# A change to a kernel

A Trainium2 kernel in raw Bass. Each change is traced through the code before it is run; then its result is given, and at the end why.

## The inputs

From the reference program:

~~~python
kernel_name = 'mk_decoder_postln_d1_seqx_r8_61fc00'
~~~

The reference program's inputs, by name, type and shape:

~~~text
x: float32 [4, 256, 256]
ctx_1024: float32 [4, 256, 128]
L0_attn_weight_qkv: float32 [3072, 256]
L0_attn_weight_proj: float32 [256, 2048]
L0_xattn_in_proj_w: float32 [256, 128]
L0_xattn_conv_w: float32 [256, 1, 4]
L0_xattn_conv_b: float32 [256]
L0_xattn_x_proj_w: float32 [40, 256]
L0_xattn_dt_proj_w: float32 [256, 8]
L0_xattn_dt_proj_b: float32 [256]
L0_xattn_A_log: float32 [256, 16]
L0_xattn_D: float32 [256]
L0_ffn_W_up: float32 [256, 256]
L0_ffn_W_down: float32 [256, 256]
L0_ffn_W_gate: float32 [8, 256]
L0_ffn_W_expert: float32 [256, 256]
~~~

## The kernel

This version passes the check below. Parts that the changes do not touch are left out, as marked.

~~~python
from contextlib import ExitStack
import concourse.bass as bass
from concourse import mybir
ALU = mybir.AluOpType
ACT = mybir.ActivationFunctionType
AX = mybir.AxisListType
F32 = mybir.dt.float32
F16 = mybir.dt.float16
BF16 = mybir.dt.bfloat16
I32 = mybir.dt.int32
P = 128
B, S, HID = 4, 256, 256
NH, NKV, D = 16, 4, 128
QPG = NH // NKV
GW = (QPG + 2) * D
NG = B * NKV
T = B * S
KT = HID // P
DM, NS, DC, DTR = 128, 16, 4, 8
DT = 256 // P
NE = 8
EPS = 1e-5
PE, ACTE, DVE, POOL = (mybir.EngineType.PE, mybir.EngineType.Activation, mybir.EngineType.DVE, mybir.EngineType.Pool)
LAG = 2
PE, ACTE, DVE, POOL = (mybir.EngineType.PE, mybir.EngineType.Activation, mybir.EngineType.DVE, mybir.EngineType.Pool)
PE, ACTE, DVE, POOL = (mybir.EngineType.PE, mybir.EngineType.Activation, mybir.EngineType.DVE, mybir.EngineType.Pool)
LAG = 2
W_SCALE = 64.0
QK_OUT = float(D) ** -0.25 / W_SCALE
V_OUT = 1.0 / 16.0
Y_OUT = 1.0 / 256.0
MASKED = -3.0e38
SMALL = 0.01
def batch_group(i):
    return (i // NKV, i % NKV) if isinstance(i, int) else ((i >> 2) & 3, i & 3)
def batch_group(i):
    return (i // NKV, i % NKV) if isinstance(i, int) else ((i >> 2) & 3, i & 3)
def decoder_kernel(nc, xT, x, wqkvT, wpT, ctxT, inT, conv_w, conv_b, xprojT, dtT, dt_b, A_log, D_skip,
                   upT, downT, gateT, expert, out):
    bc_rows = nc.dram_tensor("bc_rows", (2 * NS, T), F32, kind="Internal").ap()
    with ExitStack() as ctx:
        def sb(name, shape, dt=F32):
            return ctx.enter_context(nc.sbuf_tensor(name, shape, dt))
        def sem(name):
            return ctx.enter_context(nc.semaphore(name))
        xT_f = sb("xT_f", [P, KT, T])
        xT_hi = sb("xT_hi", [P, KT, T], F16)
        xT_lo = sb("xT_lo", [P, KT, T], F16)
        wqkv_f = sb("wqkv_f", [P, KT, NKV * GW])
        wqkv_hi = sb("wqkv_hi", [P, KT, NKV * GW], F16)
        wqkv_lo = sb("wqkv_lo", [P, KT, NKV * GW], F16)
        wp_f = sb("wp_f", [P, NH, HID])
        wp_hi = sb("wp_hi", [P, NH, HID], F16)
        wp_lo = sb("wp_lo", [P, NH, HID], F16)
        resid = sb("resid", [P, B * KT, HID])
        q_hi = sb("q_hi", [P, QPG * S], F16)
# ... lines 57 to 66 left out
        rsum = sb("rsum", [P, QPG, 2])
        ident = sb("ident", [P, P])
        ident_b = sb("ident_b", [P, P], BF16)
        mask_f = sb("mask_f", [P, P])
        mask_b = sb("mask_b", [P, P], BF16)
        in_w = sb("in_w", [P, 2 * P])
        cw = sb("cw", [P, DT, DC])
        cb = sb("cb", [P, DT])
        xp_w = sb("xp_w", [P, DT, DTR + 2 * NS])
        dt_w = sb("dt_w", [DTR, 2 * P])
        dtb = sb("dtb", [P, DT])
        a_mat = sb("a_mat", [P, DT, NS])
        d_col = sb("d_col", [P, DT])
        u = sb("u", [P, DT, T])
        dt = sb("dt", [P, DT, T])
        du = sb("du", [P, DT, T])
        y_acc = sb("y_acc", [P, DT, T])
        decay = sb("decay", [P, DT, T])
        drive = sb("drive", [P, DT, T])
        h_st = sb("h_st", [P, DT, B * (S + DC - 1)])
        b_row = sb("b_row", [P, T])
        c_row = sb("c_row", [P, T])
        xdbl = sb("xdbl", [DTR + 2 * NS, T])
        up_w = sb("up_w", [P, KT, HID])
        down_w = sb("down_w", [P, KT, HID])
        gate_w = sb("gate_w", [P, KT, NE])
        exp_w = sb("exp_w", [P, KT, HID])
        stats = sb("stats", [P, 2 * B, 6])
        mv = sb("mv", [P, 2 * B, 2])
        veps = sb("veps", [P, 2 * B])
        rstd = sb("rstd", [P, 2 * B])
        mhalf = sb("mhalf", [P, 2 * B])
        top = sb("top", [P, 2 * B, 8])
        top_d = sb("top_d", [P, 2 * B, 2])
        top_e = sb("top_e", [P, 2 * B, 2])
        top_s = sb("top_s", [P, 2 * B, 1])
        top_r = sb("top_r", [P, 2 * B, 1])
        rw = sb("rw", [P, 2 * B, 2])
        rw_sum = sb("rw_sum", [P, 2 * B, 1])
        ctx_sb = du[:, 0, :]
        x_pad = h_st[:].rearrange("p j (b l) -> p j b l", b=B)
        wq_flat = wqkv_f[:].rearrange("p k n -> p (k n)")
        z_silu = wq_flat[:, 0:2048].rearrange("p (t n) -> p t n", n=HID)
# ... lines 110 to 115 left out
        bank = [ctx.enter_context(nc.psum_tensor(f"bank{n}", [P, 512], F32)) for n in range(8)]
# ... lines 117 to 122 left out
        ctx_loaded, cw_loaded, scanw_loaded, late_loaded = sem("ctx_loaded"), sem("cw_loaded"), sem("scanw_loaded"), sem("late_loaded")
        bc_stored, b_loaded, c_loaded, out_stored = sem("bc_stored"), sem("b_loaded"), sem("c_loaded"), sem("out_stored")
        pad_zeroed, consts, consts_b = sem("pad_zeroed"), sem("consts"), sem("consts_b")
        x_hi_done, x_lo_done, x_rest_lo = sem("x_hi_done"), sem("x_lo_done"), sem("x_rest_lo")
# ... lines 127 to 138 left out
        proj_done, proj_added = sem("proj_done"), sem("proj_added")
        decay_ready, drive_ready, scan_done, hc_ready, acc_done = (sem("decay_ready"), sem("drive_ready"), sem("scan_done"),
                                                                   sem("hc_ready"), sem("acc_done"))
        st_done, mv_done, veps_done, rstd_done = sem("st_done"), sem("mv_done"), sem("veps_done"), sem("rstd_done")
        x1_ready, z_ready, gated_ready, gT_ready, res2_ready = (sem("x1_ready"), sem("z_ready"), sem("gated_ready"),
# ... lines 144 to 148 left out
        block = ctx.enter_context(nc.Block())
        def loop(engine, start, end):
            return nc.Fori(start, end, engines=[engine], hint_back_edge=True)
        @block.sync
        def _(sp):
# ... lines 154 to 158 left out
            sp.dma_start(in_w[:], inT).then_inc(ctx_loaded, 16)
            sp.dma_start(cw[:], conv_w.rearrange("(j p) k -> p j k", p=P)).then_inc(cw_loaded, 16)
            sp.dma_start(wqkv_f[:, :, GW:], wq_v[:, :, GW:]).then_inc(wq_loaded, 16)
            sp.dma_start(xp_w[:], xprojT.rearrange("(j p) n -> p j n", p=P)).then_inc(scanw_loaded, 16)
            sp.dma_start(dt_w[:], dtT).then_inc(scanw_loaded, 16)
            sp.dma_start(a_mat[:], A_log.rearrange("(j p) n -> p j n", p=P)).then_inc(scanw_loaded, 16)
            with nc.allow_non_contiguous_dma(reason="three short columns"):
                sp.dma_start(cb[:], conv_b.rearrange("(j p) -> p j", p=P)).then_inc(scanw_loaded, 16)
                sp.dma_start(dtb[:], dt_b.rearrange("(j p) -> p j", p=P)).then_inc(scanw_loaded, 16)
                sp.dma_start(d_col[:], D_skip.rearrange("(j p) -> p j", p=P)).then_inc(scanw_loaded, 16)
            sp.dma_start(wp_f[:], wpT.rearrange("(h p) n -> p h n", p=P)).then_inc(wp_loaded, 16)
            sp.dma_start(xT_f[:, :, S:], xT_v[:, :, S:]).then_inc(x_rest_loaded, 16)
            sp.dma_start(resid[:], x.rearrange("(t p) n -> p t n", p=P)).then_inc(late_loaded, 16)
            sp.dma_start(up_w[:], upT.rearrange("(k p) n -> p k n", p=P)).then_inc(late_loaded, 16)
            sp.dma_start(down_w[:], downT.rearrange("(k p) n -> p k n", p=P)).then_inc(late_loaded, 16)
            sp.dma_start(gate_w[:], gateT.rearrange("(k p) n -> p k n", p=P)).then_inc(late_loaded, 16)
            sp.dma_start(exp_w[:], expert.rearrange("(k p) n -> p k n", p=P)).then_inc(late_loaded, 16)
            sp.wait_ge(xdbl_done, 2)
            sp.dma_start(bc_rows, xdbl[DTR:, :]).then_inc(bc_stored, 16)
            sp.wait_ge(bc_stored, 16)
            sp.dma_start(b_row[:], bc_rows[0:1, :].broadcast_to((P, T))).then_inc(b_loaded, 16)
            sp.dma_start(c_row[:], bc_rows[NS:NS + 1, :].broadcast_to((P, T))).then_inc(c_loaded, 16)
            with sp.Fori(1, NS) as n:
                sp.wait_ge(drive_ready, 2 * n)
                sp.dma_start(b_row[:], bc_rows[bass.ds(n, 1), :].broadcast_to((P, T))).then_inc(b_loaded, 16)
                sp.wait_ge(hc_ready, 2 * n)
                sp.dma_start(c_row[:], bc_rows[bass.ds(n + NS, 1), :].broadcast_to((P, T))).then_inc(c_loaded, 16)
            out_v = out.rearrange("b (a p) n -> b p a n", p=P)
            for b in range(B):
                sp.wait_ge(y_ready, 2 * b + 2)
                sp.dma_start(out_v[b], res3[:, 2 * b:2 * b + 2, :]).then_inc(out_stored, 16)
            sp.wait_ge(out_stored, 16 * B)
        @block.tensor
        def _(pe):
            def products(o, lhs, rhs, start=True, stop=True, skip=False):
                n = len(lhs)
                for k in range(n):
                    (lh, ll), (rh, rl) = lhs[k], rhs[k]
                    pe.matmul(o, lh, rh, start=start and k == 0, stop=False, skip_group_check=skip)
                    pe.matmul(o, lh, rl, start=False, stop=False, skip_group_check=skip)
                    m = pe.matmul(o, ll, rh, start=False, stop=stop and k == n - 1, skip_group_check=skip)
                return m
            def wq(g, off):
                return [(wqkv_hi[:, k, bass.ds(g * GW + off, D)], wqkv_lo[:, k, bass.ds(g * GW + off, D)]) for k in range(KT)]
            def xt(at, n):
                return [(xT_hi[:, k, bass.ds(at, n)], xT_lo[:, k, bass.ds(at, n)]) for k in range(KT)]
            def q_unit(i, pair):
                b, g = batch_group(i)
                for n in range(2):
                    m = products(ps_qkv[:, n * S:(n + 1) * S], wq(g, (2 * pair + n) * D), xt(b * S, S))
                m.then_inc(qk_ready, 1)
            def k_unit(i):
                b, g = batch_group(i)
                products(ps_qkv[:, 0:S], wq(g, QPG * D), xt(b * S, S)).then_inc(qk_ready, 1)
            def v_unit(i):
                b, g = batch_group(i)
                for t in range(2):
                    m = products(ps_qkv[:, t * D:(t + 1) * D], xt(b * S + t * P, P), wq(g, (QPG + 1) * D))
                m.then_inc(v_ready, 1)
            def scores(i):
                pe.matmul(ps_s0, ident_b[:], mask_b[:].unsqueeze(1).broadcast_to((P, QPG, P)),
                          start=True, stop=False, skip_group_check=True)
                for h in range(QPG):
# ... lines 222 to 224 left out
                for pair in range(2):
                    o = ps_s1[pair]
                    pe.matmul(o[:, :, P:S], ident_b[:], mask_b[:].unsqueeze(1).broadcast_to((P, 2, P)),
                              start=True, stop=False, skip_group_check=True)
                    for n in range(2):
# ... lines 230 to 233 left out
            def transposes(i, h):
                k = 4 * i + h
                pe.wait_ge(probs_ready, k + 1)
                if not (isinstance(k, int) and k < 2):
                    pe.wait_ge(pt_out, k - 1)
                o = ps_pt[h % 2]
                pe.transpose(o[:, 0:P], e_sb[:, h, 0:P], ident[:])
                pe.transpose(o[:, P:2 * P], e_sb[:, h, P:2 * P], ident[:])
                pe.transpose(o[:, 2 * P:3 * P], e_sb[:, h, 2 * P:3 * P], ident[:]).then_inc(pt_ready, 1)
            def pv(i, h):
                k = 4 * i + h
                pe.wait_ge(pt_out, k + 1)
                if h % 2 == 0 and not (isinstance(k, int) and k == 0):
                    pe.wait_ge(o_lo_done, 2 * i + h // 2)
                o = ps_o[:, (h % 2) * S:(h % 2 + 1) * S]
                p_t = pt_sb[:, h % 2, :]
                pe.matmul(o, v_sb[:, 0, :], p_t[:, 0:S], start=True, stop=False, skip_group_check=True)
                pe.matmul(o[:, P:S], v_sb[:, 1, :], p_t[:, S:S + P], start=False, stop=True,
                          skip_group_check=True).then_inc(pv_done, 1)
            def project(i, pair):
                g = batch_group(i)[1]
                pe.wait_ge(o_lo_done, 2 * i + pair + 1)
                if pair == 0 and not (isinstance(i, int) and i == 0):
                    pe.wait_ge(proj_added, i)
                for n in range(2):
                    h = 2 * pair + n
                    w = [t[:, bass.ds(g * QPG + h, 1), :].rearrange("p a n -> p (a n)") for t in (wp_hi, wp_lo)]
                    for a in range(2):
                        m = products(ps_proj[:, a * HID:(a + 1) * HID],
                                     [(o_hi[:, h, a * P:(a + 1) * P], o_lo[:, h, a * P:(a + 1) * P])], [w],
                                     start=(h == 0 and a == 0), stop=(h == QPG - 1), skip=True)
                m.then_inc(proj_done, 1)
            def x_proj(c):
                for j in range(DT):
                    m = pe.matmul(ps_qkv[0:DTR + 2 * NS, :], xp_w[:, j, :], u[:, j, c * 512:(c + 1) * 512],
                                  start=j == 0, stop=j == DT - 1)
                m.then_inc(xp_done, 1)
            def dt_proj(j, c):
                pe.matmul(ps_qkv[:], dt_w[:, j * P:(j + 1) * P], xdbl[0:DTR, c * 512:(c + 1) * 512],
                          start=True, stop=True).then_inc(dtp_done, 1)
            pe.wait_ge(ctx_loaded, 32)
            for j in range(DT):
                for c in range(2):
                    pe.matmul(bank[4 + 2 * j + c][:], in_w[:, j * P:(j + 1) * P], ctx_sb[:, c * 512:(c + 1) * 512],
# ... lines 278 to 289 left out
            pe.wait_ge(pad_done, 4)
            def step(i, last=False, at=lambda place: None):
                transposes(i, 0)
                transposes(i, 1)
                pe.wait_ge(qkv_out, 4 * i + 4)
                at("q01")
                if not last:
                    q_unit(i + 1, 0)
                pv(i, 0)
                pv(i, 1)
                at("pv1")
                transposes(i, 2)
                transposes(i, 3)
                if not last:
                    pe.wait_ge(qkv_out, 4 * i + 5)
                    at("q23")
                    q_unit(i + 1, 1)
                at("pr01")
                project(i, 0)
                at("k")
                if not last:
                    pe.wait_ge(qkv_out, 4 * i + 6)
                    k_unit(i + 1)
                pv(i, 2)
                pv(i, 3)
                at("pv3")
                if not last:
                    pe.wait_ge(qkv_out, 4 * i + 7)
                    pe.wait_ge(exp_done, 4 * i + 4)
                    scores(i + 1)
                    at("v")
                    v_unit(i + 1)
                at("pr23")
                project(i, 1)
                at("end")
            def in_step0(place):
                if place == "q01":
                    pe.wait_ge(wq_lo_done, 2)
                elif place == "pr01":
                    pe.wait_ge(wp_lo_done, 1)
                elif place == "pr23":
                    pe.wait_ge(qkv_out, 8)
                    pe.wait_ge(scanw_loaded, 16 * 6)
                    pe.wait_ge(u_done, 2)
                    x_proj(0)
                elif place == "end":
                    pe.wait_ge(xdbl_done, 1)
                    x_proj(1)
            def in_step1(place):
                if place == "q01":
                    pe.wait_ge(wq_lo_done, 3)
                    pe.wait_ge(xdbl_done, 2)
                elif place == "pr01":
                    pe.wait_ge(wp_lo_done, 2)
                elif place == "pv1":
                    pe.wait_ge(qkv_out, 9)
                    dt_proj(0, 0)
                elif place == "q23":
                    pe.wait_ge(dt_out, 1)
                elif place == "k":
                    pe.wait_ge(qkv_out, 10)
                    dt_proj(0, 1)
                    pe.wait_ge(dt_out, 2)
                elif place == "pv3":
                    pe.wait_ge(qkv_out, 11)
                    dt_proj(1, 0)
                elif place == "v":
                    pe.wait_ge(dt_out, 3)
                elif place == "pr23":
                    pe.wait_ge(qkv_out, 12)
                    dt_proj(1, 1)
                elif place == "end":
                    pe.wait_ge(dt_out, 4)
                    pe.wait_ge(wq_lo_done, NKV)
                    pe.wait_ge(wp_lo_done, NKV)
                    pe.wait_ge(x_rest_lo, 2)
            step(0, at=in_step0)
            step(1, at=in_step1)
            with loop(PE, 2, NG - 1) as i:
                step(i)
            step(NG - 1, last=True)
            pe.wait_ge(late_loaded, 16 * 5)
            for b in range(B):
# ... lines 373 to 377 left out
                m.then_inc(gT_ready, 1)
            pe.wait_ge(proj_added, NG)
            for b in range(B):
                pe.wait_ge(x2_ready, 2 * b + 2)
# ... lines 382 to 398 left out
            for t in range(2 * B):
                o = bank[(5, 6, 7, 0, 1, 2)[t % 6]]
                pe.wait_ge(relu_done, t // 2 + 1 if t < 6 else B)
                if t == 3:
                    pe.wait_ge(relu_done, 3)
# ... lines 404 to 411 left out
        def _(act):
# ... lines 413 to 416 left out
            for c in range(2):
                for j in range(DT):
                    act.wait_ge(in_done, 2 * j + c + 1)
                    act.activation(x_pad[:, j, 2 * c:2 * c + 2, DC - 1:],
                                   bank[4 + 2 * j + c][:].rearrange("p (b l) -> p b l", b=2), ACT.Copy).then_inc(pad_done, 1)
            def qk_high(i, unit):
                act.wait_ge(qk_ready, 3 * i + unit + 1)
                o, n = ((q_hi[:, 0:512], 512), (q_hi[:, 512:1024], 512), (k_hi[:], 256))[unit]
                act.activation(o, ps_qkv[:, 0:n], ACT.Copy, scale=QK_OUT).then_inc(qk_hi, 1)
            def exps(i, h):
                act.wait_ge(max_done, 3 * i + 1)
                if not (isinstance(i, int) and i == 0):
                    act.wait_ge(pt_ready, 4 * i + h - 3)
                act.activation(e_sb[:, h, 0:P], ps_s0[:, h, :], ACT.Exp, bias=negmax[:, h:h + 1], accum_out=esum[:, h, 0:1])
                act.wait_ge(max_done, 3 * i + 2 + h // 2)
                act.activation(e_sb[:, h, P:], ps_s1[h // 2][:, h % 2, :], ACT.Exp, bias=negmax[:, QPG + h:QPG + h + 1],
                               accum_out=esum[:, h, 1:2]).then_inc(exp_done, 1)
            def pt_copy(i, h):
                k = 4 * i + h
                act.wait_ge(pt_ready, k + 1)
                if not (isinstance(k, int) and k < 2):
                    act.wait_ge(pv_done, k - 1)
                act.activation(pt_sb[:, h % 2, :], ps_pt[h % 2][:, 0:3 * P], ACT.Copy).then_inc(pt_out, 1)
            def o_high(i, pair):
                act.wait_ge(pv_done, 4 * i + 2 * pair + 2)
                if not (isinstance(i, int) and i == 0):
                    act.wait_ge(proj_done, 2 * i + pair - 1)
                act.activation(o_hi[:, 2 * pair:2 * pair + 2, :].rearrange("p h s -> p (h s)"), ps_o[:],
                               ACT.Copy).then_inc(o_hi_done, 1)
            def scan_decay(n, j):
                act.wait_ge(scan_done, 2 * n + j + 1)
                act.activation(decay[:, j, :].rearrange("p (b l) -> p b l", b=B)[:, :, 1:],
                               dt[:, j, :].rearrange("p (b l) -> p b l", b=B)[:, :, 1:], ACT.Exp,
                               scale=a_mat[:, j, bass.ds(n, 1)]).then_inc(decay_ready, 1)
            for unit in range(3):
                qk_high(0, unit)
            act.wait_ge(x_rest_loaded, 16)
            act.activation(xT_hi[:, :, S:], xT_f[:, :, S:], ACT.Copy).then_inc(x_hi_done, 1)
            for h in range(QPG):
                exps(0, h)
            def step(i, slot, last=False):
                pt_copy(i, 0)
                pt_copy(i, 1)
                if not last:
                    qk_high(i + 1, 0)
                o_high(i, 0)
                pt_copy(i, 2)
                pt_copy(i, 3)
                slot(0)
                if not last:
                    qk_high(i + 1, 1)
                slot(1)
                if not last:
                    qk_high(i + 1, 2)
                slot(2)
                o_high(i, 1)
                if not last:
                    for h in range(QPG):
                        exps(i + 1, h)
                slot(3)
            def in_step0(slot):
                if slot == 0:
                    act.wait_ge(scanw_loaded, 16 * 6)
                    act.activation(a_mat[:], a_mat[:], ACT.Exp).then_inc(a_exp, 1)
                if slot == 1:
                    act.wait_ge(conv0_done, DC)
                    act.activation(u[:, 0, :], decay[:, 0, :], ACT.Silu, bias=cb[:, 0:1]).then_inc(u_done, 1)
                    act.wait_ge(conv1_done, 2 * DC - 1)
                    act.activation(u[:, 1, :], decay[:, 1, :], ACT.Silu, bias=cb[:, 1:2]).then_inc(u_done, 1)
                if slot == 3:
                    for c in range(2):
                        act.wait_ge(xp_done, c + 1)
                        act.activation(xdbl[:, c * 512:(c + 1) * 512], ps_qkv[0:DTR + 2 * NS, :],
                                       ACT.Copy).then_inc(xdbl_done, 1)
            def dt_copy(j, c):
                act.wait_ge(dtp_done, 2 * j + c + 1)
                w = slice(c * 512, (c + 1) * 512)
                act.activation(decay[:, j, w], ps_qkv[:], ACT.Abs, bias=dtb[:, j:j + 1])
                act.activation(du[:, j, w], ps_qkv[:], ACT.Relu, bias=dtb[:, j:j + 1]).then_inc(dt_out, 1)
            def soft_log(j):
                act.wait_ge(dt_out, 2 * j + 2)
                act.activation(decay[:, j, :], decay[:, j, :], ACT.Exp, scale=-1.0).then_inc(sp_exp, 1)
                act.wait_ge(sp_exp, j + 1)
                act.activation(dt[:, j, :], decay[:, j, :], ACT.Ln, bias=1.0).then_inc(sp_ln, 1)
            def in_step1(slot):
                if slot == 0:
                    dt_copy(0, 0)
                if slot == 1:
                    dt_copy(0, 1)
                if slot == 2:
                    soft_log(0)
                if slot == 3:
                    dt_copy(1, 0)
                    dt_copy(1, 1)
                    soft_log(1)
            step(0, in_step0)
            step(1, in_step1)
            act.wait_ge(a_done, 1)
            act.wait_ge(dt_ready, 2)
            def scan_slots(n):
                return lambda slot: scan_decay(n, slot) if slot < DT else None
            with loop(ACTE, 2, NG - 1) as i:
                step(i, scan_slots(i - LAG))
            step(NG - 1, scan_slots(NG - 1 - LAG), last=True)
            for n in range(NS - LAG, NS):
                for j in range(DT):
                    scan_decay(n, j)
            for b in range(B):
                act.wait_ge(x1_ready, 2 * b + 2)
                act.activation(z_silu[:, 2 * b:2 * b + 2, :], resid[:, 2 * b:2 * b + 2, :], ACT.Silu).then_inc(z_ready, 1)
            for b in range(B):
                act.wait_ge(x2T_ps, b + 1)
                act.activation(x2T[:, :, b * S:(b + 1) * S], bank[4 + b][:].rearrange("p (k s) -> p k s", k=KT),
                               ACT.Copy).then_inc(x2T_ready, 1)
            for b in range(B):
                act.wait_ge(up_done, b + 1)
                act.activation(hidden[:, :, b * S:(b + 1) * S], bank[b][:].rearrange("p (k s) -> p k s", k=KT),
                               ACT.Relu).then_inc(relu_done, 1)
            for b in range(B):
                act.wait_ge(route, 7 * b + 3)
                act.activation(top_e[:, 2 * b:2 * b + 2, :], top_d[:, 2 * b:2 * b + 2, :], ACT.Exp).then_inc(route_exp, 1)
        @block.vector
        def _(dve):
            dve.wait_ge(x_hi_done, 1)
            dve.tensor_tensor(xT_lo[:, :, 0:S], xT_f[:, :, 0:S], xT_hi[:, :, 0:S], ALU.subtract).then_inc(x_lo_done, 1)
            def wq_low(g):
                dve.wait_ge(wq_hi_done, g + 1)
                w = slice(g * GW, (g + 1) * GW)
                dve.scalar_tensor_tensor(out=wqkv_lo[:, :, w], in0=wqkv_f[:, :, w], scalar=W_SCALE, in1=wqkv_hi[:, :, w],
                                         op0=ALU.mult, op1=ALU.subtract).then_inc(wq_lo_done, 1)
            def wp_low(g):
                dve.wait_ge(wp_hi_done, g + 1)
                w = slice(g * QPG, (g + 1) * QPG)
                dve.scalar_tensor_tensor(out=wp_lo[:, w, :], in0=wp_f[:, w, :], scalar=W_SCALE, in1=wp_hi[:, w, :],
                                         op0=ALU.mult, op1=ALU.subtract).then_inc(wp_lo_done, 1)
            def conv_tap(k):
                acc = decay[:, 0, :].rearrange("p (b l) -> p b l", b=B)
                if k == 0:
                    dve.wait_ge(cw_loaded, 16)
                    dve.wait_ge(pad_zeroed, 1)
                    dve.wait_ge(pad_done, 3)
                    dve.tensor_scalar(acc, x_pad[:, 0, :, 0:S], cw[:, 0, 0:1], None, ALU.mult).then_inc(conv0_done, 1)
                else:
                    dve.wait_ge(conv0_done, k)
                    dve.scalar_tensor_tensor(out=acc, in0=x_pad[:, 0, :, k:k + S], scalar=cw[:, 0, k:k + 1], in1=acc,
                                             op0=ALU.mult, op1=ALU.add).then_inc(conv0_done, 1)
            def qkv_low(i, unit):
                dve.wait_ge(qk_hi, 3 * i + unit + 1)
                o, hi, n = ((q_lo[:, 0:512], q_hi[:, 0:512], 512), (q_lo[:, 512:1024], q_hi[:, 512:1024], 512),
                            (k_lo[:], k_hi[:], 256))[unit]
                dve.scalar_tensor_tensor(out=o, in0=ps_qkv[:, 0:n], scalar=QK_OUT, in1=hi, op0=ALU.mult,
                                         op1=ALU.subtract).then_inc(qkv_out, 1)
            def v_copy(i):
                dve.wait_ge(v_ready, i + 1)
                dve.tensor_scalar(v_sb[:].rearrange("p t d -> p (t d)"), ps_qkv[:, 0:2 * D], V_OUT, None,
                                  ALU.mult).then_inc(qkv_out, 1)
            def row_max(i):
                for n, (o, ps) in enumerate(((negmax[:, 0:QPG], ps_s0), (negmax[:, QPG:QPG + 2], ps_s1[0]),
                                             (negmax[:, QPG + 2:], ps_s1[1]))):
                    dve.wait_ge(scores_ready, 3 * i + n + 1)
                    dve.tensor_reduce(o, ps, AX.X, ALU.max, negate=True).then_inc(max_done, 1)
            def normalise_probs(i, h):
                dve.wait_ge(exp_done, 4 * i + h + 1)
                dve.reciprocal(rsum[:, h, :], esum[:, h, :]).then_inc(rsum_ready, 1)
                dve.wait_ge(rsum_ready, 4 * i + h + 1)
                dve.tensor_scalar(e_sb[:, h, 0:P], e_sb[:, h, 0:P], rsum[:, h, 0:1], None, ALU.mult)
                dve.tensor_scalar(e_sb[:, h, P:], e_sb[:, h, P:], rsum[:, h, 1:2], None, ALU.mult).then_inc(probs_ready, 1)
            def add_projection(i):
                dve.wait_ge(proj_done, 2 * i + 2)
                if not (isinstance(i, int) and i == 0):
                    dve.wait_ge(proj_added, i)
                r = resid[:, bass.ds(batch_group(i)[0] * 2, 2), :].rearrange("p a n -> p (a n)")
                dve.scalar_tensor_tensor(out=r, in0=ps_proj[:], scalar=Y_OUT, in1=r, op0=ALU.mult,
                                         op1=ALU.add).then_inc(proj_added, 1)
            def o_low(i, pair):
                dve.wait_ge(o_hi_done, 2 * i + pair + 1)
                dve.tensor_tensor(o_lo[:, 2 * pair:2 * pair + 2, :].rearrange("p h s -> p (h s)"), ps_o[:],
                                  o_hi[:, 2 * pair:2 * pair + 2, :].rearrange("p h s -> p (h s)"),
                                  ALU.subtract).then_inc(o_lo_done, 1)
            def scan(n, j):
                m = 2 * n + j
                dve.wait_ge(decay_ready, m + 1)
                dve.wait_ge(drive_ready, m + 1)
                dve.wait_ge(acc_done, m + 1)
                dve.tensor_tensor_scan(h_st[:, j, 0:T], decay[:, j, :], drive[:, j, :], 0.0, ALU.mult,
                                       ALU.add).then_inc(scan_done, 1)
            def times_c(n, j):
                dve.wait_ge(scan_done, 2 * n + j + 3)
                dve.wait_ge(c_loaded, 16 * n + 16)
                dve.tensor_tensor(h_st[:, j, 0:T], h_st[:, j, 0:T], c_row[:], ALU.mult).then_inc(hc_ready, 1)
            wq_low(0)
            conv_tap(0)
            conv_tap(1)
            qkv_low(0, 0)
            conv_tap(2)
            qkv_low(0, 1)
            conv_tap(3)
            qkv_low(0, 2)
            wq_low(1)
            row_max(0)
            normalise_probs(0, 0)
            v_copy(0)
            normalise_probs(0, 1)
            def step(i, slot, last=False):
                normalise_probs(i, 2)
                normalise_probs(i, 3)
                slot(0)
                if not last:
                    qkv_low(i + 1, 0)
                if not (isinstance(i, int) and i == 0):
                    add_projection(i - 1)
                o_low(i, 0)
                slot(1)
                if not last:
                    qkv_low(i + 1, 1)
                slot(2)
                if not last:
                    qkv_low(i + 1, 2)
                o_low(i, 1)
                slot(3)
                if not last:
                    row_max(i + 1)
                    normalise_probs(i + 1, 0)
                    v_copy(i + 1)
                    normalise_probs(i + 1, 1)
            def series_of(j):
                e, r, small = decay[:, j, :], drive[:, j, :], h_st[:, j, 0:T]
                dve.wait_ge(sp_exp, j + 1)
                dve.tensor_scalar(r, e, 1.0 / 3.0, None, ALU.mult).then_inc(series, 1)
                dve.wait_ge(series, 4 * j + 1)
                dve.scalar_tensor_tensor(out=r, in0=r, scalar=-0.5, in1=e, op0=ALU.add, op1=ALU.mult).then_inc(series, 1)
                dve.wait_ge(series, 4 * j + 2)
                dve.scalar_tensor_tensor(out=r, in0=r, scalar=1.0, in1=e, op0=ALU.add, op1=ALU.mult).then_inc(series, 1)
                dve.tensor_scalar(small, e, SMALL, None, ALU.is_lt).then_inc(series, 1)
                dve.wait_ge(series, 4 * j + 4)
                dve.wait_ge(sp_ln, j + 1)
                dve.copy_predicated(dt[:, j, :], small.bitcast(I32), r).then_inc(dt_log, 1)
                dve.wait_ge(dt_log, j + 1)
                dve.tensor_tensor(dt[:, j, :], dt[:, j, :], du[:, j, :], ALU.add).then_inc(dt_ready, 1)
                dve.memset(decay[:, j, :].rearrange("p (b l) -> p b l", b=B)[:, :, 0:1], 0.0).then_inc(scan_done, 1)
            def in_step0(slot):
                if slot == 0:
                    dve.wait_ge(late_loaded, 16 * 5)
                    wp_low(0)
                if slot == 1:
                    wq_low(2)
                    dve.wait_ge(a_exp, 1)
                    dve.tensor_scalar(a_mat[:], a_mat[:], -1.0, None, ALU.mult).then_inc(a_done, 1)
                if slot == 2:
                    wp_low(1)
            def in_step1(slot):
                if slot == 0:
                    wq_low(3)
                if slot == 1:
                    wp_low(2)
                if slot == 2:
                    wp_low(3)
                if slot == 3:
                    series_of(0)
            def scan_slots(n):
                return lambda slot: (scan, times_c)[slot % 2](n, slot // 2)
            step(0, in_step0)
            step(1, in_step1)
            series_of(1)
            with loop(DVE, 2, NG - 1) as i:
                step(i, scan_slots(i - LAG))
            step(NG - 1, scan_slots(NG - 1 - LAG), last=True)
            add_projection(NG - 1)
            dve.wait_ge(proj_added, NG)
            for n in range(NS - LAG, NS):
                for slot in range(4):
                    scan_slots(n)(slot)
            def moments(buf, nth, ready=None, per=1):
                for t in range(2 * B):
                    if ready is not None:
                        dve.wait_ge(ready, (t // per) + 1)
                    dve.bn_stats(stats[:, t, :], buf[:, t, :]).then_inc(st_done, 1)
                    if t % 2:
                        dve.wait_ge(st_done, 8 * nth + t + 1)
                        for s in (t - 1, t):
                            dve.bn_aggr(mv[:, s, :], stats[:, s, :]).then_inc(mv_done, 1)
            def normalise(buf, nth, done):
                for t in range(2 * B):
                    dve.wait_ge(rstd_done, 4 * nth + t // 2 + 1)
                    dve.tensor_scalar(buf[:, t, :], buf[:, t, :], mv[:, t, 0:1], rstd[:, t:t + 1], ALU.subtract,
                                      ALU.mult).then_inc(done, 1)
            moments(resid, 0)
            normalise(resid, 0, x1_ready)
            dve.wait_ge(acc_done, 2 * NS + 2)
            for b in range(B):
                dve.wait_ge(z_ready, b + 1)
                dve.tensor_tensor(gated[:, 2 * b:2 * b + 2, :], y_acc[:, :, b * S:(b + 1) * S], z_silu[:, 2 * b:2 * b + 2, :],
                                  ALU.mult).then_inc(gated_ready, 1)
            dve.wait_ge(gated_ready, B)
            dve.wait_ge(x1_ready, 2 * B)
# ... lines 712 to 717 left out
            for b in range(B):
# ... lines 719 to 723 left out
                dve.wait_ge(route, n + 2)
                dve.tensor_tensor(top_d[:, two, :], top[:, two, 0:2], top[:, two, 0:1].broadcast_to((P, 2, 2)),
                                  ALU.subtract).then_inc(route, 1)
                dve.wait_ge(route_exp, b + 1)
# ... lines 728 to 730 left out
                dve.wait_ge(route, n + 5)
                dve.tensor_tensor(rw[:, two, :], top_e[:, two, :], top_r[:, two, :].broadcast_to((P, 2, 2)),
                                  ALU.mult).then_inc(route, 1)
                dve.wait_ge(route, n + 6)
                dve.tensor_tensor(rw_sum[:, two, :], rw[:, two, 0:1], rw[:, two, 1:2], ALU.add).then_inc(route, 1)
            dve.wait_ge(x2_ready, 2 * B)
            for t in range(2 * B):
# ... lines 738 to 740 left out
                dve.scalar_tensor_tensor(out=res3[:, t, :], in0=o[:, HID:], scalar=rw_sum[:, t, :], in1=res2[:, t, :],
                                         op0=ALU.mult, op1=ALU.add).then_inc(mix_done, 1)
                dve.wait_ge(mix_done, 2 * t + 1)
                dve.tensor_tensor(res3[:, t, :], o[:, 0:HID], res3[:, t, :], ALU.add).then_inc(mix_done, 1)
# ... lines 745 to 748 left out
        def _(pool):
# ... lines 750 to 761 left out
            def wq_high(g):
                w = slice(g * GW, (g + 1) * GW)
                pool.tensor_scalar(wqkv_hi[:, :, w], wqkv_f[:, :, w], W_SCALE, 1.0, ALU.mult, ALU.mult).then_inc(wq_hi_done, 1)
            def wp_high(g):
                w = slice(g * QPG, (g + 1) * QPG)
                pool.tensor_scalar(wp_hi[:, w, :], wp_f[:, w, :], W_SCALE, 1.0, ALU.mult, ALU.mult).then_inc(wp_hi_done, 1)
            def conv_tap(k):
                acc = decay[:, 1, :].rearrange("p (b l) -> p b l", b=B)
                tap = drive[:, 1, :].rearrange("p (b l) -> p b l", b=B)
                if k == 0:
                    pool.wait_ge(pad_done, 4)
                else:
                    pool.wait_ge(conv1_done, 2 * k - 1)
                pool.tensor_scalar(acc if k == 0 else tap, x_pad[:, 1, :, k:k + S], cw[:, 1, k:k + 1], 1.0, ALU.mult,
                                   ALU.mult).then_inc(conv1_done, 1)
                if k:
                    pool.wait_ge(conv1_done, 2 * k)
                    pool.tensor_tensor(acc, acc, tap, ALU.add).then_inc(conv1_done, 1)
# ... lines 780 to 795 left out
            pool.wait_ge(scanw_loaded, 16 * 6)
            for j in range(DT):
                pool.wait_ge(u_done, j + 1)
                pool.tensor_scalar(y_acc[:, j, :], u[:, j, :], d_col[:, j:j + 1], 1.0, ALU.mult, ALU.mult).then_inc(acc_done, 1)
            for j in range(DT):
                pool.wait_ge(dt_ready, j + 1)
                pool.tensor_tensor(du[:, j, :], dt[:, j, :], u[:, j, :], ALU.mult).then_inc(du_done, 1)
            def drive_in(n, j):
                pool.wait_ge(b_loaded, 16 * n + 16)
                pool.wait_ge(scan_done, 2 * n + j + 1)
                pool.tensor_tensor(drive[:, j, :], du[:, j, :], b_row[:], ALU.mult).then_inc(drive_ready, 1)
            def accumulate(n, j):
                pool.wait_ge(hc_ready, 2 * n + j + 1)
                pool.wait_ge(acc_done, 2 * n + j + 1)
                pool.tensor_tensor(y_acc[:, j, :], y_acc[:, j, :], h_st[:, j, 0:T], ALU.add).then_inc(acc_done, 1)
            pool.wait_ge(du_done, DT)
            for j in range(DT):
                drive_in(0, j)
# ... lines 814 to 819 left out
            for nth in range(3):
                for b in range(B):
                    n = 4 * nth + b
                    two = slice(2 * b, 2 * b + 2)
                    pool.wait_ge(mv_done, 2 * n + 2)
                    pool.tensor_scalar(veps[:, two], mv[:, two, 1], EPS, None, ALU.add).then_inc(veps_done, 1)
                    pool.wait_ge(veps_done, n + 1)
                    pool.tensor_tensor(rstd[:, two], veps[:, two], mhalf[:, two], ALU.pow).then_inc(rstd_done, 1)
def kernel(x, ctx_1024, L0_attn_weight_qkv, L0_attn_weight_proj, L0_xattn_in_proj_w, L0_xattn_conv_w, L0_xattn_conv_b,
# ... lines 829 to 844 left out
    for name, a in layout.items():
        a = np.ascontiguousarray(a)
        arrays[f"in_{name}"] = a
        args.append(nc.dram_tensor(f"in_{name}", a.shape, mybir.dt.from_np(a.dtype), kind="ExternalInput").ap())
    args.append(nc.dram_tensor("out_y", (B, S, HID), F32, kind="ExternalOutput").ap())
# ... lines 850 to 853 left out
~~~

## The check

Each version is built for the chip and then run in the instruction-level simulator with its race detector on. The run must end, and the outputs must be finite and agree with the reference within bounds. A version can fail by a data race, a semaphore race, a deadlock, NaN or inf, wrong values, a read of memory that it has not written, or a refusal by the build. The simulator fills memory that was never written with NaN and refuses most reads of bytes that still belong to an earlier tile. The race detector takes semaphore waits and drains, with what follows from them, as order. Queue order serves between TensorE's matmuls and transposes, except in the row-tile case below; on another engine it does not order a compute instruction's write after an earlier compute instruction's read, whatever the distance. It also counts as data races, when nothing orders them, two engines on one PSUM bank and 32-partition quadrant, reads included; two matmuls from different row tiles of one tiling mode into one bank and quadrant; and two Pool instructions in which different Q7 cores both read or both write the same 16 partitions, the cores being counted from each operand's start partition. A wait on an engine's compute instruction covers its earlier compute instructions. Most reads of SBUF or PSUM bytes last written under another tensor's name are refused, padding included.

## Change 1, to the kernel above

~~~diff
--- before.py
+++ after.py
@@ -25,12 +25,25 @@
 PE, ACTE, DVE, POOL = (mybir.EngineType.PE, mybir.EngineType.Activation, mybir.EngineType.DVE, mybir.EngineType.Pool)
 PE, ACTE, DVE, POOL = (mybir.EngineType.PE, mybir.EngineType.Activation, mybir.EngineType.DVE, mybir.EngineType.Pool)
 LAG = 2
+PE, ACTE, DVE, POOL = (mybir.EngineType.PE, mybir.EngineType.Activation, mybir.EngineType.DVE, mybir.EngineType.Pool)
+PE, ACTE, DVE, POOL = (mybir.EngineType.PE, mybir.EngineType.Activation, mybir.EngineType.DVE, mybir.EngineType.Pool)
+PE, ACTE, DVE, POOL = (mybir.EngineType.PE, mybir.EngineType.Activation, mybir.EngineType.DVE, mybir.EngineType.Pool)
+LAG = 2
+PE, ACTE, DVE, POOL = (mybir.EngineType.PE, mybir.EngineType.Activation, mybir.EngineType.DVE, mybir.EngineType.Pool)
+PE, ACTE, DVE, POOL = (mybir.EngineType.PE, mybir.EngineType.Activation, mybir.EngineType.DVE, mybir.EngineType.Pool)
+PE, ACTE, DVE, POOL = (mybir.EngineType.PE, mybir.EngineType.Activation, mybir.EngineType.DVE, mybir.EngineType.Pool)
+PE, ACTE, DVE, POOL = (mybir.EngineType.PE, mybir.EngineType.Activation, mybir.EngineType.DVE, mybir.EngineType.Pool)
+LAG = 2
 W_SCALE = 64.0
 QK_OUT = float(D) ** -0.25 / W_SCALE
 V_OUT = 1.0 / 16.0
 Y_OUT = 1.0 / 256.0
 MASKED = -3.0e38
 SMALL = 0.01
+def batch_group(i):
+    return (i // NKV, i % NKV) if isinstance(i, int) else ((i >> 2) & 3, i & 3)
+def batch_group(i):
+    return (i // NKV, i % NKV) if isinstance(i, int) else ((i >> 2) & 3, i & 3)
 def batch_group(i):
     return (i // NKV, i % NKV) if isinstance(i, int) else ((i >> 2) & 3, i & 3)
 def batch_group(i):
@@ -85,7 +98,7 @@
         drive = sb("drive", [P, DT, T])
         h_st = sb("h_st", [P, DT, B * (S + DC - 1)])
         b_row = sb("b_row", [P, T])
-        c_row = sb("c_row", [P, T])
+        c_row = sb("c_row", [P, 2, T])
         xdbl = sb("xdbl", [DTR + 2 * NS, T])
         up_w = sb("up_w", [P, KT, HID])
         down_w = sb("down_w", [P, KT, HID])
@@ -177,12 +190,19 @@
             sp.dma_start(bc_rows, xdbl[DTR:, :]).then_inc(bc_stored, 16)
             sp.wait_ge(bc_stored, 16)
             sp.dma_start(b_row[:], bc_rows[0:1, :].broadcast_to((P, T))).then_inc(b_loaded, 16)
-            sp.dma_start(c_row[:], bc_rows[NS:NS + 1, :].broadcast_to((P, T))).then_inc(c_loaded, 16)
-            with sp.Fori(1, NS) as n:
+            sp.dma_start(c_row[:, 0, :], bc_rows[NS:NS + 1, :].broadcast_to((P, T))).then_inc(c_loaded, 16)
+            sp.wait_ge(c_loaded, 16)
+            sp.dma_start(c_row[:, 1, :], bc_rows[NS + 1:NS + 2, :].broadcast_to((P, T))).then_inc(c_loaded, 16)
+            with sp.Fori(1, NS - 1) as n:
+                half, row = sp.snap((n + 1) & 1), sp.snap(n + 1 + NS)
                 sp.wait_ge(drive_ready, 2 * n)
                 sp.dma_start(b_row[:], bc_rows[bass.ds(n, 1), :].broadcast_to((P, T))).then_inc(b_loaded, 16)
                 sp.wait_ge(hc_ready, 2 * n)
-                sp.dma_start(c_row[:], bc_rows[bass.ds(n + NS, 1), :].broadcast_to((P, T))).then_inc(c_loaded, 16)
+                sp.wait_ge(c_loaded, 16 * n + 16)
+                sp.dma_start(c_row[:, bass.ds(half, 1), :], bc_rows[bass.ds(row, 1), :].broadcast_to((P, T))
+                             ).then_inc(c_loaded, 16)
+            sp.wait_ge(drive_ready, 2 * NS - 2)
+            sp.dma_start(b_row[:], bc_rows[NS - 1:NS, :].broadcast_to((P, T))).then_inc(b_loaded, 16)
             out_v = out.rearrange("b (a p) n -> b p a n", p=P)
             for b in range(B):
                 sp.wait_ge(y_ready, 2 * b + 2)
@@ -462,18 +482,17 @@
                 o_high(i, 0)
                 pt_copy(i, 2)
                 pt_copy(i, 3)
+                if not last:
+                    qk_high(i + 1, 1)
                 slot(0)
                 if not last:
-                    qk_high(i + 1, 1)
+                    qk_high(i + 1, 2)
                 slot(1)
-                if not last:
-                    qk_high(i + 1, 2)
-                slot(2)
                 o_high(i, 1)
                 if not last:
                     for h in range(QPG):
                         exps(i + 1, h)
-                slot(3)
+                slot(2)
             def in_step0(slot):
                 if slot == 0:
                     act.wait_ge(scanw_loaded, 16 * 6)
@@ -483,7 +502,7 @@
                     act.activation(u[:, 0, :], decay[:, 0, :], ACT.Silu, bias=cb[:, 0:1]).then_inc(u_done, 1)
                     act.wait_ge(conv1_done, 2 * DC - 1)
                     act.activation(u[:, 1, :], decay[:, 1, :], ACT.Silu, bias=cb[:, 1:2]).then_inc(u_done, 1)
-                if slot == 3:
+                if slot == 2:
                     for c in range(2):
                         act.wait_ge(xp_done, c + 1)
                         act.activation(xdbl[:, c * 512:(c + 1) * 512], ps_qkv[0:DTR + 2 * NS, :],
@@ -503,14 +522,14 @@
                     dt_copy(0, 0)
                 if slot == 1:
                     dt_copy(0, 1)
+                    soft_log(0)
                 if slot == 2:
-                    soft_log(0)
-                if slot == 3:
                     dt_copy(1, 0)
                     dt_copy(1, 1)
                     soft_log(1)
             step(0, in_step0)
             step(1, in_step1)
+            act.preload_act_table(ACT.Exp)
             act.wait_ge(a_done, 1)
             act.wait_ge(dt_ready, 2)
             def scan_slots(n):
@@ -603,7 +622,8 @@
             def times_c(n, j):
                 dve.wait_ge(scan_done, 2 * n + j + 3)
                 dve.wait_ge(c_loaded, 16 * n + 16)
-                dve.tensor_tensor(h_st[:, j, 0:T], h_st[:, j, 0:T], c_row[:], ALU.mult).then_inc(hc_ready, 1)
+                dve.tensor_tensor(h_st[:, j, 0:T], h_st[:, j, 0:T], c_row[:, bass.ds(n & 1, 1), :].rearrange("p a t -> p (a t)"),
+                                  ALU.mult).then_inc(hc_ready, 1)
             wq_low(0)
             conv_tap(0)
             conv_tap(1)
@@ -632,8 +652,8 @@
                 slot(2)
                 if not last:
                     qkv_low(i + 1, 2)
+                slot(3)
                 o_low(i, 1)
-                slot(3)
                 if not last:
                     row_max(i + 1)
                     normalise_probs(i + 1, 0)
@@ -674,18 +694,24 @@
                 if slot == 3:
                     series_of(0)
             def scan_slots(n):
-                return lambda slot: (scan, times_c)[slot % 2](n, slot // 2)
+                def slot(s):
+                    if s >= 2 or not (isinstance(n, int) and n == 0):
+                        (scan, times_c)[s % 2](*((n - 1, 1) if s < 2 else (n, 0)))
+                return slot
             step(0, in_step0)
             step(1, in_step1)
             series_of(1)
-            with loop(DVE, 2, NG - 1) as i:
+            step(LAG, scan_slots(0))
+            with loop(DVE, LAG + 1, NG - 1) as i:
                 step(i, scan_slots(i - LAG))
             step(NG - 1, scan_slots(NG - 1 - LAG), last=True)
             add_projection(NG - 1)
             dve.wait_ge(proj_added, NG)
             for n in range(NS - LAG, NS):
-                for slot in range(4):
-                    scan_slots(n)(slot)
+                for s in range(4):
+                    scan_slots(n)(s)
+            scan(NS - 1, 1)
+            times_c(NS - 1, 1)
             def moments(buf, nth, ready=None, per=1):
                 for t in range(2 * B):
                     if ready is not None:
~~~

### Trace

1. Hunks in order.
- Constants and `batch_group` are defined again with the same values.
- `c_row` grows from [P, T] to [P, 2, T], 4 KiB more per partition.
- SP now loads C row 0 and row 1 first. The loop over n = 1..14 loads B row n and C row n+1 into half (n+1)&1, and B row 15 follows it. Touched: `b_row`, `c_row`, `b_loaded`, `c_loaded`, `drive_ready`, `hc_ready`.
- ACT `step` moves slot 0 after `qk_high(i + 1, 1)` and slot 1 after `qk_high(i + 1, 2)`. Old slot 3 is now slot 2.
- ACT `in_step0` puts the xdbl copies in slot 2. `in_step1` puts `soft_log(0)` in slot 1 and the j = 1 work in slot 2. `preload_act_table` is added.
- DVE `times_c` reads half n&1.
- DVE `step` puts slot 3 before `o_low(i, 1)`.
- DVE `scan_slots` now gives scan/times_c (n-1, 1), then (n, 0). Step 2 is peeled, and a tail scan/times_c (15, 1) is added.
- No hunk touches the PE block.

2. C double buffer: can a load overwrite a half still being read?
- Row 0 goes to half 0 (`c_loaded` 16). After `wait_ge(c_loaded, 16)`, row 1 goes to half 1 (32).
- n = 1: row 2 goes to half 0, after `hc_ready` 2, which is times_c(0,0) and (0,1). Those are the readers of half 0.
- n = 7: row 8 goes to half 0 after `hc_ready` 14, so times_c(6,1) is finished.
- n = 14: row 15 goes to half 1 after `hc_ready` 28, so times_c(13,1) is finished.
- `wait_ge(c_loaded, 16 * n + 16)` before each load leaves one DMA in flight on the semaphore, so `c_loaded` 16n+16 means exactly rows 0..n have landed. `times_c` waits for that.
- The dynamic destination is [P, 1, T] and its source is [P, T]. Whether the builder accepts the extra unit dimension is not shown by the printed lines.

3. B row: SP waits for `drive_ready` 2n before row n, and for 30 (2*16-2) before row 15. Both readers of the previous row are then done, and the sixteen loads of `b_row` remain.

4. DVE scan order.
- Step 2, n = 0: slots 0 and 1 are skipped. Slots 2 and 3 do scan(0,0), times_c(0,0).
- Step 3: (0,1), then (1,0).
- Step 9, n = 7: (6,1), then (7,0).
- Step 15, n = 13: (12,1), then (13,0).
- Tail: (13,1), (14,0), (14,1), (15,0), then the added (15,1).
- All 32 pairs run in the old order, so the values 2n+j+3 on `scan_done` still match. In the loop i starts at 3, so n-1 is never negative.

5. Does the skew starve ACT's `scan_decay`?
- At step i, `scan_decay(n, 0)` needs `scan_done` 2n+1, which is scan(n-1,0) from DVE step i-1.
- `scan_decay(n, 1)` needs 2n+2, which is scan(n-1,1) in DVE slot 0 of step i. That slot waits for decay(n-1,1) from ACT step i-1.
- DVE slot 2 needs decay(n,0) from ACT slot 0, after `qk_high(i + 1, 1)`. DVE's `qkv_low(i + 1, 1)` precedes that slot anyway.
- No cycle shows here. Pool's main loop is left out (lines 814 to 819), but the order of the increments it meets is unchanged.

6. ACT step 0 with moved slots.
- `qk_high(1, 1)` waits for `qk_ready` 5. PE's `q_unit(1, 1)` needs `qkv_out` 5, from DVE's `qkv_low(1, 0)`, which comes before DVE slot 1 waits on `a_exp`. ACT therefore reaches slot 0 and posts `a_exp`.
- `qk_high(1, 2)` waits for `qk_ready` 6. PE's `k_unit(1)` needs `qkv_out` 6, posted after DVE's `a_exp` wait is met.
- Slot 1 then does the Silu pair, and PE's "pr23" wait for `u_done` 2 is met.
- The xdbl copies still follow the exps, as in the old slot 3. Step 0 can finish.

7. ACT step 1: do the moved slots still meet PE's insertions? With i = 1 PE issues:
- "q01", then `q_unit(2, 0)`, giving `qk_ready` 7; then pv(1,0), pv(1,1).
- "pv1": `wait_ge(qkv_out, 9)`, then `dt_proj(0, 0)` into `ps_qkv`, giving `dtp_done` 1.
- transposes (1,2) and (1,3), then `wait_ge(qkv_out, 4 * i + 5)`, which is 9.
- "q23": `pe.wait_ge(dt_out, 1)`.
- Only then `q_unit(2, 1)`, giving `qk_ready` 8.

ACT with i = 1 now issues:
- pt_copy 0 and 1, `qk_high(2, 0)` (needs 7, met), `o_high(1, 0)`, pt_copy 2 and 3 (`pt_ready` 7 and 8 are met, since PE issues those transposes before "q23").
- `qk_high(i + 1, 1)`, which is `act.wait_ge(qk_ready, 3 * 2 + 1 + 1)`, so 8.
- Only afterwards slot(0), whose `dt_copy(0, 0)` gives `dt_out` 1.

8. Can anything else break that circle?
- `dt_out` is incremented in the printed code only at the Relu in `dt_copy`, and its first call is ACT step 1, slot 0. The step 0 callback has none.
- `qk_ready` before this point is 3 (unit 0) + 3 (unit 1) + 1 = 7. Only `q_unit` and `k_unit` raise it, and PE is parked in front of the eighth.
- PE waits for `dt_out` 1 while ACT waits for `qk_ready` 8. The waits are in program order on their engines, so neither passes.
- The old order called `slot(0)` before `qk_high(i + 1, 1)`, which is what PE's "q23" wait relies on.

9. Is the next place the same? PE's "k" issues `dt_proj(0, 1)` and waits for `dt_out` 2 before `k_unit(2)`. ACT now has `qk_high(2, 2)`, needing `qk_ready` 9, ahead of slot 1's `dt_copy(0, 1)`. That is a second circle of the same kind, behind the first.

10. Other moves, briefly.
- DVE's `series_of(0)` now precedes `o_low(1, 1)`. `soft_log(0)` in ACT slot 1 precedes `o_high(1, 1)`, so that pairing is consistent on its own.
- `preload_act_table` touches no data buffer of the kernel.
- DVE in step 1 would halt at `qkv_low(2, 1)`, waiting on `qk_hi` 8, and Pool and SP would wait behind it.

11. Weighing. The C-row double buffer and the skewed scan order hold. The ACT reorder does not fit PE's step 1, and the circle `dt_out` 1 / `qk_ready` 8 is independent of timing. No data race or wrong value was found ahead of it. The remaining alternative is a build refusal over the [P, 1, T] against [P, T] DMA, which is less likely. The forecast is a deadlock in step 1.

Verdict before the run: it deadlocks (chance of passing: 3 in 100).

### Result

The version deadlocked.

~~~text
DeadlockException: Deadlock detected!
simulate(): machine quiescent with 47 timeline(s) still parked — deadlock:
  core 0 I-1146: parked on SemWait { wait: SyncWait { sync_type: semaphore, id: 140, ant_name: Some("qk_ready"), wait_mode: sem_ge_imm, wait_value: Some(8), wait_reg: None }, receive_overhead_ns: 8 }
  core 0 I-1475: parked on SemWait { wait: SyncWait { sync_type: semaphore, id: 142, ant_name: Some("qk_hi"), wait_mode: sem_ge_imm, wait_value: Some(8), wait_reg: None }, receive_overhead_ns: 7 }
[cut]
~~~

## Trying a fix

Steps 7 and 8 found it: I-1146 is ACT's `qk_high(2, 1)` parked on `qk_ready` 8; I-1475, DVE's `qkv_low(2, 1)` on `qk_hi` 8, follows. The message is cut before PE. Step 9's second circle is mended too, by an early slot used only in step 1.

~~~diff
--- before.py
+++ after.py
@@ -483,4 +483,5 @@
                 pt_copy(i, 2)
                 pt_copy(i, 3)
+                slot(3)
                 if not last:
                     qk_high(i + 1, 1)
@@ -519,8 +520,9 @@
                 act.activation(dt[:, j, :], decay[:, j, :], ACT.Ln, bias=1.0).then_inc(sp_ln, 1)
             def in_step1(slot):
+                if slot == 3:
+                    dt_copy(0, 0)
                 if slot == 0:
-                    dt_copy(0, 0)
+                    dt_copy(0, 1)
                 if slot == 1:
-                    dt_copy(0, 1)
                     soft_log(0)
                 if slot == 2:
~~~

`dt_copy(0, 0)` now precedes `qk_high(2, 1)`, and `dt_copy(0, 1)` precedes `qk_high(2, 2)`, so PE gets `dt_out` 1 and 2 before ACT needs `qk_ready` 8 and 9. The other callbacks ignore slot 3, so the later `scan_decay` places and the skewed scan stay. The remaining risk is a hidden fault in the scan loop, above all in Pool's left-out lines; the printed counts agree, so a pass is likely. Chance of passing: 87 in 100.

The patched version passed the check.

The pass bears out the forecast, and the patch cures the fault: in step 1 `dt_out` 1 and 2 come before ScalarE waits for `qk_ready` 8 and 9. The C-row halves and the skewed scan ran with it. No run tested them or the two moved copies alone, and the patched version was not run on a chip. Given up: in step 1 ScalarE issues its instructions in the original order again; the moved slots remain in the other steps.

## Why change 1 failed

The deciding rule is in the code: each engine takes its waits in program order, so a wait cannot be met while the other engine, before posting what would meet it, waits for an increment that stands behind that wait. Before the change, `slot(0)` before `qk_high(i + 1, 1)` protected these lines. The Trainium skill's page on debugging hangs names an unsatisfiable set of semaphore waits as a cause, so a chip would hang too (not run).

The trace in hindsight. Steps 7 and 8 decided the verdict, and they hold.

Step 9's second circle was never reached in the failing version.

Step 2's doubt over the [P, 1, T] destination was settled when the simulator started. The patched version's pass then ran that loop to the end with values within bounds, and with it the orders of steps 3 to 5, including Pool's left-out main loop.

To carry over. When work moves behind a semaphore wait on its engine, here by a callback slot, list what it increments in each step, and check whether what the wait needs is posted only after some engine has waited, directly or through others, for one of those increments.
